# A change to a kernel

A Trainium2 kernel in raw Bass. Each change is traced through the code before it is run; then its result is given, and at the end why.

## The inputs

From the reference program:

~~~python
kernel_name = 'mk_gnn_preln_d1_gnn_r8_8262ed'
_drawn_inputs = setup_inputs
def setup_inputs(seed: int=0):
    np.random.seed(seed)
    _w = jnp.asarray
    def _rec_inputs():
        import jax
        import jax.numpy as jnp
        _gk = jax.random.key(seed)
        x = -0.0002117 + 1 * jax.random.normal(jax.random.fold_in(_gk, 1), (6250, 512), jnp.float32)
        src = jax.random.randint(jax.random.fold_in(_gk, 2), (100000,), 0, 6250, jnp.int32)
        dst = jax.random.randint(jax.random.fold_in(_gk, 3), (100000,), 0, 6250, jnp.int32)
        _o = jnp.argsort(dst, stable=True)
        src = src[_o]
        dst = dst[_o]
        return (x, src, dst)
    x, src, dst = _rec_inputs()
    def _L0_gnn_setup():
        import jax, jax.numpy as jnp
        import numpy as np
        N = 6250
        E = 20000
        D = 512
        H = 512
        NEG_SLOPE = 0.01
        def _cheb_norm(src, dst, n):
            deg = jax.ops.segment_sum(jnp.ones((src.shape[0],), jnp.float32), src, num_segments=n)
            dinv = jnp.where(deg > 0, jax.lax.rsqrt(jnp.maximum(deg, 1.0)), 0.0)
            return -dinv[src] * dinv[dst]
        def _cheb_conv(x, src, dst, norm, W0, W1, b):
            def prop(h):
                return jax.ops.segment_sum(h[src] * norm[:, None], dst, num_segments=x.shape[0])
            out = x @ W0
            tx1 = prop(x)
            out = out + tx1 @ W1
            return out + b
        def _layer_norm(x, gamma, beta, eps=1e-05):
            mu = jnp.mean(x, axis=-1, keepdims=True)
            var = jnp.mean(jnp.square(x - mu), axis=-1, keepdims=True)
            return (x - mu) * jax.lax.rsqrt(var + eps) * gamma + beta
        key = jax.random.key(seed)
        ks = jax.random.split(key, 8)
        s_in = 1.0 / np.sqrt(D)
        s_h = 1.0 / np.sqrt(H)
        x = jax.random.normal(ks[0], (N, D), jnp.float32)
        edge_index = jax.random.randint(ks[1], (2, E), 0, N, dtype=jnp.int64)
        return {'x': x, 'W1_0': jax.random.normal(ks[2], (D, H), jnp.float32) * s_in, 'W1_1': jax.random.normal(ks[3], (D, H), jnp.float32) * s_in, 'b1': jnp.zeros((H,), jnp.float32), 'gamma': jnp.ones((H,), jnp.float32), 'beta': jnp.zeros((H,), jnp.float32), 'W2_0': jax.random.normal(ks[4], (H, H), jnp.float32) * s_h, 'W2_1': jax.random.normal(ks[5], (H, H), jnp.float32) * s_h, 'b2': jnp.zeros((H,), jnp.float32), 'edge_index': edge_index}
    _L0_gnn_all = _L0_gnn_setup()
    _L0_gnn_in = {k: v for k, v in _L0_gnn_all.items() if k in ('W1_0', 'W1_1', 'b1', 'gamma', 'beta', 'W2_0', 'W2_1', 'b2')}
    del _L0_gnn_all
    return {'x': x, 'src': src, 'dst': dst, 'L0_gnn_W1_0': _L0_gnn_in['W1_0'], 'L0_gnn_W1_1': _L0_gnn_in['W1_1'], 'L0_gnn_b1': _L0_gnn_in['b1'], 'L0_gnn_gamma': _L0_gnn_in['gamma'], 'L0_gnn_beta': _L0_gnn_in['beta'], 'L0_gnn_W2_0': _L0_gnn_in['W2_0'], 'L0_gnn_W2_1': _L0_gnn_in['W2_1'], 'L0_gnn_b2': _L0_gnn_in['b2']}
def setup_inputs(seed=0):
    import zlib
    import numpy as np
    out = dict(_drawn_inputs(seed))
    spreads = {'L0_gnn_b1': (0.0, 0.1),
     'L0_gnn_gamma': (1.0, 0.2),
     'L0_gnn_beta': (0.0, 0.1),
     'L0_gnn_b2': (0.0, 0.1)}
    factors = {}
    for name, (base, spread) in spreads.items():
        noise = np.random.default_rng([zlib.crc32(name.encode()), seed]).standard_normal(out[name].shape)
        drawn = base * np.exp(spread * noise) if base else spread * noise
        out[name] = jnp.asarray(drawn.astype(out[name].dtype))
    for name, factor in factors.items():
        out[name] = (out[name] * factor).astype(out[name].dtype)
    return out
~~~

## The kernel

This version passes the check below. Parts that the changes do not touch are left out, as marked.

~~~python
from contextlib import ExitStack
import concourse.bass as bass
from concourse import mybir
F32 = mybir.dt.float32
F32R = mybir.dt.float32r
I32 = mybir.dt.int32
U32 = mybir.dt.uint32
BF16 = mybir.dt.bfloat16
ALU = mybir.AluOpType
ACT = mybir.ActivationFunctionType
AX_X = mybir.AxisListType.X
P = 128
EPS = 1e-5
SLOPE = 0.01
class Count:
    def __init__(self, sem, base=0):
        self.sem, self.base, self.n = sem, base, 0
    def add(self, instruction):
        instruction.then_inc(self.sem, 1)
        self.n += 1
    def settle(self, engine):
        engine.wait_ge(self.sem, self.base + self.n)
def gnn_kernel(nc, x, src, dst, W10, W11, b1, gamma, beta, W20, W21, b2, out):
    N, D = x.shape
    E = src.shape[0]
    KC = D // P
    TR = 125
    NT = N // TR
    XH = 5
    NH = NT // XH
    GJ = 10
    NG = NT // GJ
    TA = 112
    EP = 125
    EC = E // EP
    HC = EC // NT
    SLOTS = 15
    CAP = SLOTS * P
    STRIDE = 1892
    NC = 53
    LAST = 110
    BASE_MAX = N - P
    STATIC = 120
    SPLIT = (0, 1, 2, 3, 6, 7, 9, 10, 14)
    NS = len(SPLIT)
    NBUF = 9
    NB = 3
    GW = 5
    TILE_SHIFT = 22
    TILE_MUL = -(-2**TILE_SHIFT // NT)
    assert NT * TR == N and NT == GJ * NG and NT == XH * NH and GJ % XH == 0 and EP * EC == E and HC * NT == EC
    assert HC % 2 == 0 and NT % 2 == 0 and NC % 2 == 1 and NS % NB == 0 and SLOTS % GW == 0
    assert (NC - 2) * STRIDE + CAP < E and (NC - 1) * STRIDE + CAP >= E and STATIC * (NC - 2) + P >= N - LAST
    for node in range(N):
        exact = node * TILE_MUL
        for near in (exact * (1 - 2.0**-23), exact * (1 + 2.0**-23)):
            assert int(near) >> TILE_SHIFT == node // NT and near < 2**31
    table = [nc.dram_tensor(f"table{n}", [N, D], F32, kind="Internal").ap() for n in range(2)]
    node_scales = nc.dram_tensor("node_scales", [N, 4], F32, kind="Internal").ap()
    ctx = ExitStack()
    with ctx:
        def sb(name, shape, dt=F32):
            return ctx.enter_context(nc.sbuf_tensor(name, shape, dt))
        def sem(name):
            return ctx.enter_context(nc.semaphore(name))
        arena = sb("arena", [P, NT * D])
        nodes = arena[0:TR, :].rearrange("p (t n) -> p t n", n=D)
        def room(first, count):
            return arena[:, first * D:(first + count) * D].rearrange("p (c n) -> p c n", n=D)
        rows = [room(u * SLOTS, SLOTS) for u in range(2)]
        weights_2 = [room(2 * SLOTS + k * KC, KC) for k in range(2)]
# ... lines 72 to 75 left out
        stage, txs, txT = [room(at_own + 4 + n, 1)[:, 0, :] for n in range(3)]
        gen_rows = room(at_own + 7, 1)[0:EP, 0, :]
        assert at_own + 8 <= NT
        high = [sb(f"high{a}", [P, D], F32R)[:, :] for a in range(NBUF)]
        low = [sb(f"low{a}", [P, D], F32R)[:, :] for a in range(NBUF)]
# ... lines 81 to 91 left out
        loc_now = sb("loc_now", [P, 2, SLOTS])
        src_i = sb("src_i", [EP, EC], I32)
        dst_f = sb("dst_f", [EP, EC])
        work = sb("work", [P, XH + 2, D])
        node_vec = sb("node_vec", [TR, 12, NT])
        scal_all = sb("scal_all", [TR, NT, 4])
        scal = sb("scal", [P, NC * 4])
# ... lines 99 to 105 left out
        nxt_i = sb("nxt_i", [EP, 1], I32)
# ... lines 107 to 112 left out
        base_i = sb("base_i", [1, NC], I32)
# ... lines 114 to 121 left out
        room_d = weights_1[1][:, :, :].rearrange("p a b -> p (a b)")
        rhot = room_c[0:EP, 0:TR * HC].bitcast(BF16).rearrange("p (u g n c) -> p u g n c", u=2, n=TR, c=2)
        qhot = room_d[0:EP, 0:NT * HC].bitcast(BF16).rearrange("p (u g n c) -> p u g n c", u=2, n=NT, c=2)
        r_b = room_d[0:EP, NT * HC:NT * HC + EC // 2].bitcast(BF16)
        q_b = room_d[0:EP, NT * HC + EC // 2:NT * HC + EC].bitcast(BF16)
        iota_n = room_d[0:EP, NT * HC + EC:NT * HC + EC + TR].bitcast(BF16).rearrange("p (n c) -> p n c", c=2)
        junk = work[0:TR, 0:XH, :].rearrange("p a b -> p (a b)").bitcast(BF16).rearrange("p (j n) -> p j n", n=D)
        scratch = work[0:EP, XH:XH + 2, :].rearrange("p a b -> p (a b)")
        tmp1 = scratch[:, 0:EC].bitcast(I32)
        sortcmp = scratch[:, 0:EC]
        dst_i = dst_f[:, :].bitcast(I32)
        dst_slots = loc_all[:, :].bitcast(I32)
        ps = [ctx.enter_context(nc.psum_tensor(f"ps{n}", [P, 512], F32)) for n in range(8)]
        tx_ps, tr_ps, mm_ps, high_ps = [ps[0], ps[1]], ps[2], [ps[3], ps[4]], [ps[5], ps[6], ps[7]]
        hist_ps, misc_ps = ps[5], ps[6]
        s_src, s_dst, s_nxt, s_edges = sem("src_in"), sem("dst_in"), sem("nxt_in"), sem("chunk_edges_in")
        s_w = [sem(f"w{L}_in") for L in range(2)]
        s_vec = sem("bias_gamma_beta_in")
        s_iota = sem("iota_done")
        s_const = sem("constants_done")
        s_setup = sem("setup_steps")
        s_x = [sem(f"x_in{h}") for h in range(NH)]
        s_sums, s_mean, s_ssq = sem("row_sums_ready"), sem("mean_ready"), sem("row_squares_ready")
# ... lines 145 to 148 left out
        s_deg1, s_sqdeg = sem("deg_ready"), sem("sqrt_deg_ready")
        s_scales, s_scal_out = sem("node_scales_ready"), sem("node_scales_out")
        s_norm, s_ha, s_hd = sem("norm_ready"), sem("scalar_h_ready"), sem("vector_h_ready")
        s_viol, s_violsum = sem("viol_ready"), sem("viol_in_psum")
        s_base, s_basesum, s_flag = sem("base_ready"), sem("base_in_psum"), sem("flag_ready")
        s_idx, s_dsts = sem("edge_src_in"), sem("edge_dst_in")
        s_loc = sem("loc_ready")
        s_tab = sem("table0_out")
        s_gath = [[sem(f"slot_rows_in{u}_{c}") for c in range(SLOTS)] for u in range(2)]
        s_pass, s_dpass, s_apass = sem("pool_passed"), sem("vector_passed"), sem("scalar_passed")
        s_idxc = sem("idx_copied")
        s_locc = sem("loc_copied")
        s_hot = sem("hot_ready")
        s_slot = sem("slot_summed")
        s_tx = sem("tx_in_psum")
        s_txs = sem("txs_ready")
        s_t1, s_txT = sem("txT_in_psum"), sem("txT_ready")
        s_own = [sem(f"own_rows_in{u}") for u in range(2)]
        s_scal = sem("scales_in")
        s_t2, s_ownT = sem("ownT_in_psum"), sem("ownT_ready")
        s_do, s_d1 = sem("own_dense_done"), sem("dense_in_psum")
        s_epi = sem("epilogue_steps")
        s_evar, s_estd = sem("epi_var_ready"), sem("epi_std_ready")
        s_hips, s_high, s_low = sem("high_in_psum"), sem("high_ready"), sem("low_ready")
        s_h1 = sem("h1_ready")
        s_slope, s_hs1 = sem("sloped_ready"), sem("hs1_ready")
        s_tab1 = sem("table1_out")
        s_xr = [sem(f"residual_in{u}") for u in range(2)]
        s_res = sem("residual_added")
        s_fin = sem("out_ready")
        s_out = sem("out_out")
# ... lines 180 to 184 left out
        def col(a, t):
            return a[:, bass.ds(t, 1)]
        def split_no(L, i, c):
            return (L * NC + i) * NS + SPLIT.index(c)
        def last_use(L, i, a):
            if a >= NBUF:
                return (L * NC + i + 2) * SLOTS + SPLIT[a - NBUF] + 1
            before = max(b for b in range(NS) if b % NBUF == a)
            return (L * NC + i + 1) * SLOTS + SPLIT[before] + 1
        def scale(i, n):
            return scal[:, bass.ds(i * 4 + n, 1)]
        def use_no(L, u, h):
            return L * ((NC + 1) // 2 if u == 0 else NC // 2) + h
        def hot_of(u, c):
            return hots[:, (u * SLOTS + c) * P:(u * SLOTS + c + 1) * P]
        K_EPI = 5
        def chunks_of(engine, step):
            step(0, 0, 0)
            step(1, 1, 0)
            with engine.Fori(0, NC // 2 - 2) as k:
                step(2 * k + 2, 0, k + 1)
                step(2 * k + 3, 1, k + 1)
            for i in range(NC - 3, NC):
                step(i, i % 2, i // 2)
        def at_least(i, n):
            return not isinstance(i, int) or i >= n
        def at_most(i, n):
            return not isinstance(i, int) or i <= n
        @block.sync
        def _(sp):
            x_rows = x.rearrange("(p t) n -> p t n", t=NT)
            table_rows = table[0].rearrange("(p t) n -> p t n", t=NT)
            parts = ((0, TA), (TA, TR))
            sp.dma_start(src_i[:, :], src.rearrange("(p c) -> p c", p=EP)).then_inc(s_src, 16)
            for h in range(NH):
                for n0, n1 in parts:
                    sp.dma_start(nodes[n0:n1, h * XH:(h + 1) * XH, :],
                                 x_rows[n0:n1, h * XH:(h + 1) * XH, :]).then_inc(s_x[h], 16)
            def edge_slots(array, target, s):
                sp.dma_start(target[:, 0:(NC - 1) * SLOTS].rearrange("p (k c) -> p k c", c=SLOTS),
                             bass.AP(array.tensor, 0, [[SLOTS, P], [STRIDE, NC - 1], [1, SLOTS]])).then_inc(s, 16)
                sp.dma_start(target[:, (NC - 1) * SLOTS:NC * SLOTS],
                             array[E - CAP:E].rearrange("(p c) -> p c", c=SLOTS)).then_inc(s, 16)
            edge_slots(dst, dst_slots, s_dsts)
            edge_slots(src, idx_all, s_idx)
            sp.wait_ge(s_scales, 1)
            sp.dma_start(node_scales.rearrange("(p t) c -> p (t c)", t=NT),
                         scal_all[:, :, :].rearrange("p t c -> p (t c)")).then_inc(s_scal_out, 16)
            for h in range(NH):
                sp.wait_ge(s_ha, 3 * (h + 1))
                sp.wait_ge(s_hd, 2 * (h + 1))
                for n0, n1 in parts:
                    sp.dma_start(table_rows[n0:n1, h * XH:(h + 1) * XH, :],
                                 nodes[n0:n1, h * XH:(h + 1) * XH, :]).then_inc(s_tab, 16)
            for k, w in enumerate((W10, W11)):
                sp.dma_start(weights[0][k][:, :, :], w.rearrange("(k p) n -> p k n", p=P)).then_inc(s_w[0], 16)
            def first_node(i):
                return sp.value_load(base_i[0:1, bass.ds(i, 1)], min_val=0, max_val=BASE_MAX)
            def load_own(L, i, u):
                sp.dma_start(own[u], table[L][bass.ds(first_node(i), P), :]).then_inc(s_own[u], 16)
            def load_residual(i, u):
                sp.dma_start(xin[u], x[bass.ds(first_node(i), P), :]).then_inc(s_xr[u], 16)
            def store_chunk(array, i, s):
                if isinstance(i, int) and i == NC - 1:
                    sp.dma_start(array[N - LAST:N, :], stage[P - LAST:P, :]).then_inc(s, 16)
                else:
                    sp.dma_start(array[bass.ds(first_node(i), P), :], stage).then_inc(s, 16)
            sp.wait_ge(s_base, 1)
            sp.wait_ge(s_tab, 2 * 16 * NH)
            for L in range(2):
                if L == 1:
                    sp.wait_ge(s_tab1, 16 * (NC + 1))
                load_own(L, 0, 0)
                load_own(L, 1, 1)
                if L == 0:
                    for target, array in ((bias1, b1), (gam, gamma), (bet, beta), (bias2, b2)):
                        sp.dma_start(target, array.partition_broadcast(P)).then_inc(s_vec, 16)
                else:
                    load_residual(0, 0)
                    load_residual(1, 1)
                sp.wait_ge(s_t2, L * NC + 1)
                load_own(L, 2, 0)
                sp.wait_ge(s_t2, L * NC + 2)
                load_own(L, 3, 1)
                if L == 0:
                    for k, w in enumerate((W20, W21)):
                        sp.dma_start(weights[1][k], w.rearrange("(k p) n -> p k n", p=P)).then_inc(s_w[1], 16)
                array, s, s_ready = (out, s_out, s_fin) if L else (table[1], s_tab1, s_hs1)
                def done(i, u):
                    if at_most(i, NC - 5):
                        sp.wait_ge(s_t2, L * NC + i + 3)
                        load_own(L, i + 4, u)
                    sp.wait_ge(s_ready, i + 3)
                    store_chunk(array, i, s)
                    if L == 1 and at_most(i, NC - 3):
                        load_residual(i + 2, u)
                with sp.Fori(0, NC // 2 - 2) as k:
                    done(2 * k, 0)
                    done(2 * k + 1, 1)
                for i in range(NC - 5, NC):
                    done(i, i % 2)
            sp.wait_ge(s_out, 16 * (NC + 1))
        @block.gpsimd
        def _(pool):
            nc.gpsimd.iota(iota_i[:, :], pattern=[[1, P]], base=0, channel_multiplier=0).then_inc(s_iota, 1)
            nc.gpsimd.iota(part_i[:, :], pattern=[[1, 1]], base=0, channel_multiplier=1).then_inc(s_iota, 1)
            bad = {}
            def gather_chunk(L, i, u):
                n = L * NC + i
                pool.wait_ge(s_idxc, n + 1)
                for c in range(SLOTS):
                    if c % GW == 0:
                        pool.wait_ge(s_slot, n * SLOTS + c + GW)
                        pool.sem_inc(s_pass, 1)
                    nc.gpsimd.indirect_dma_start(
                        out=rows[u][:, c, :], out_offset=None, in_=table[L][:, :],
                        in_offset=bass.IndirectOffsetOnAxis(ap=idx_now[:, u, c:c + 1].bitcast(U32), axis=0),
                    ).then_inc(s_gath[u][c], 16)
                with pool.If(bad["pool"] > 0):
                    with pool.Fori(0, EC) as e:
                        m = n * EC + e
                        pool.wait_ge(s_gmm, m + 1)
                        nc.gpsimd.tensor_copy(gen_idx[:, :], src_i[:, bass.ds(e, 1)]).then_inc(s_gidx, 1)
                        pool.wait_ge(s_gidx, m + 1)
                        pool.sem_inc(s_pass, 1)
                        nc.gpsimd.indirect_dma_start(
                            out=gen_rows, out_offset=None, in_=table[L][:, :],
                            in_offset=bass.IndirectOffsetOnAxis(ap=gen_idx[:, 0:1].bitcast(U32), axis=0),
                        ).then_inc(s_ggath, 16)
                    pool.wait_ge(s_gmm, (n + 1) * EC + 1)
                    pool.sem_inc(s_pass, 1)
                    nc.gpsimd.inc_swdge_sem([s_ggath], [16 * EC], mode="sub")
                    pool.sem_inc(s_greset, 1)
            pool.wait_ge(s_base, 1)
            pool.wait_ge(s_scal_out, 16)
            with pool.Fori(0, NC) as i:
                first = pool.value_load(base_i[0:1, bass.ds(i, 1)], min_val=0, max_val=BASE_MAX)
                pool.dma_start(scal[:, bass.ds(i * 4, 4)],
                               node_scales[bass.ds(first, P), :]).then_inc(s_scal, 16)
            pool.wait_ge(s_flag, 1)
            bad["pool"] = pool.value_load(flag_i[0:1, 0:1], min_val=0, max_val=1)
            pool.wait_ge(s_tab, 2 * 16 * NH)
            for L in range(2):
                if L == 1:
                    pool.wait_ge(s_tab1, 16 * (NC + 1))
                with pool.Fori(0, NC // 2) as k:
                    gather_chunk(L, 2 * k, 0)
                    gather_chunk(L, 2 * k + 1, 1)
                gather_chunk(L, NC - 1, 0)
        @block.scalar
        def _(act):
            act.dma_start(dst_i, dst.rearrange("(p c) -> p c", p=EP)).then_inc(s_dst, 16)
            act.wait_ge(s_setup, 1)
            with nc.allow_non_contiguous_dma(reason="single edges of the edge list"):
                act.dma_start(nxt_i[0:EP - 1, :],
                              dst[EC:E].rearrange("(p c) -> p c", c=EC)[:, 0:1]).then_inc(s_nxt, 16)
                act.dma_start(edge_i[0:1, 0, 0:NC - 2],
                              dst[0:(NC - 2) * STRIDE].rearrange("(k c) -> c k", c=STRIDE)[STRIDE - 1:STRIDE, :]
                              ).then_inc(s_edges, 16)
                act.dma_start(edge_i[0:1, 0, NC - 2:NC - 1],
                              dst[E - CAP - 1:E - CAP].rearrange("(k c) -> k c", c=1)).then_inc(s_edges, 16)
                act.dma_start(edge_i[0:1, 1, 0:NC - 2],
                              dst[CAP:CAP + (NC - 2) * STRIDE].rearrange("(k c) -> c k", c=STRIDE)[0:1, :]
                              ).then_inc(s_edges, 16)
                act.dma_start(edge_i[0:1, 1, NC - 2:NC - 1],
                              dst[CAP + (NC - 2) * STRIDE:CAP + (NC - 2) * STRIDE + 1].rearrange("(k c) -> k c", c=1)
                              ).then_inc(s_edges, 16)
            def row_sums(g):
                for j in range(GJ):
                    t = g * GJ + j
                    if j % XH == 0:
                        act.wait_ge(s_x[t // XH], 32)
                    last = nc.scalar.activation(nodes[:, t, :], nodes[:, t, :], ACT.Copy, accum_out=col(row_sum, t))
                last.then_inc(s_sums, 1)
            def row_squares(g):
                act.wait_ge(s_mean, g + 1)
                if g:
                    act.wait_ge(s_ssq, g)
                for j in range(GJ):
                    t = g * GJ + j
                    last = nc.scalar.activation(junk[:, j, :], nodes[:, t, :], ACT.Square, bias=col(nmean, t),
                                                accum_out=col(row_ssq, t))
                last.then_inc(s_ssq, 1)
            def take_stds(g):
                act.wait_ge(s_var, g + 1)
                nc.scalar.activation(row_std[:, g * GJ:(g + 1) * GJ], row_veps[:, g * GJ:(g + 1) * GJ],
                                     ACT.Sqrt).then_inc(s_std, 1)
# ... lines 372 to 374 left out
                    row_sums(g + 1)
                row_squares(g)
                if g >= 1:
                    take_stds(g - 1)
            take_stds(NG - 1)
            act.wait_ge(s_deg1, 1)
            nc.scalar.activation(sqdeg, deg1, ACT.Sqrt).then_inc(s_sqdeg, 1)
            act.wait_ge(s_norm, 1)
            for h in range(NH):
                for t in range(h * XH, h * XH + 3):
                    nc.scalar.activation(nodes[:, t, :], nodes[:, t, :], ACT.Relu, bias=col(bias_all, t),
                                         scale=col(scale_all, t)).then_inc(s_ha, 1)
            def copy_idx(L, i, u):
                nc.scalar.copy(idx_now[:, u, :], idx_all[:, bass.ds(i * SLOTS, SLOTS)]).then_inc(s_idxc, 1)
            def make_high(L, i, u, h, which):
                for c in which:
                    a = SPLIT.index(c)
                    s = split_no(L, i, c)
                    act.wait_ge(s_gath[u][c], 16 * (use_no(L, u, h) + 1))
                    if not isinstance(s, int) or s >= NB:
                        act.wait_ge(s_low, s - NB + 1)
                    nc.scalar.copy(high_ps[a % NB][:, :].bitcast(F32R), rows[u][:, c, :]).then_inc(s_hips, 1)
                    act.wait_ge(s_slot, last_use(L, i, a))
                    nc.scalar.copy(high[a % NBUF], rows[u][:, c, :]).then_inc(s_high, 1)
            def take_tx(L, i, u):
                n = L * NC + i
                act.wait_ge(s_tx, n + 1)
                act.wait_ge(s_t1, n + 1)
                act.sem_inc(s_apass, 1)
                nc.scalar.activation(txs, tx_ps[u][:, :], ACT.Copy, scale=scale(i, 0)).then_inc(s_txs, 1)
            def copy_txT(L, i):
                n = L * NC + i
                act.wait_ge(s_t1, n + 2)
                act.wait_ge(s_d1, n + 1)
                nc.scalar.copy(txT, tr_ps[:, :]).then_inc(s_txT, 1)
            def copy_own(L, i, u):
                n = L * NC + i
                act.wait_ge(s_t2, n + 1)
                if L == 1 and not at_least(i, 1):
                    act.wait_ge(s_do, n + 1)
                elif at_least(i, 2) or L == 1:
                    act.wait_ge(s_do, n)
                nc.scalar.copy(ownT[u], tr_ps[:, :]).then_inc(s_ownT, 1)
            def take_std(i):
                act.wait_ge(s_evar, i + 1)
                nc.scalar.activation(std[:, 0:1], veps[:, 0:1], ACT.Sqrt).then_inc(s_estd, 1)
            def make_sloped(i, u):
                act.wait_ge(s_h1, i + 1)
                if at_least(i, 1):
                    act.wait_ge(s_hs1, i + 2)
                act.sem_inc(s_apass, 1)
                nc.scalar.activation(sloped, mm_ps[u][:, :], ACT.Copy, scale=scale(i, 3)).then_inc(s_slope, 1)
            def layer(L):
                def act_step(i, u, h):
                    def highs(a0, a1):
                        make_high(L, i, u, h, SPLIT[a0:a1])
                    highs(0, 2)
                    copy_own(L, i, u)
                    if L == 0 and at_least(i, 2):
                        take_std(i - 2)
                    highs(2, 4)
                    if L == 0 and at_least(i, 2):
                        make_sloped(i - 2, u)
                    highs(4, 6)
                    if at_least(i, 1):
                        if L == 0 and isinstance(i, int) and i == 1:
                            act.wait_ge(s_scal, 16 * NC)
                        take_tx(L, i - 1, 1 - u)
                    highs(6, 8)
                    if at_least(i, 1):
                        copy_txT(L, i - 1)
                    highs(8, NS)
                    if at_most(i, NC - 3):
                        for c in range(SLOTS):
                            if c not in SPLIT:
                                act.wait_ge(s_gath[u][c], 16 * (use_no(L, u, h) + 1))
                        copy_idx(L, i + 2, u)
                copy_idx(L, 0, 0)
                copy_idx(L, 1, 1)
# ... lines 454 to 470 left out
        def _(dve):
            setup = Count(s_setup)
            dve.sem_inc(s_hist, 2)
            dve.sem_inc(s_slot, 2 * SLOTS)
# ... lines 475 to 482 left out
            dve.sem_inc(s_out, 16)
            setup.add(nc.vector.memset(nxt_i[:, :], N))
            setup.add(nc.vector.memset(ones[:, :], 1.0))
            setup.add(nc.vector.memset(ones_row[:, :], 1.0))
            setup.add(nc.vector.memset(zeros_b[:, :], 0.0))
            setup.add(nc.vector.memset(scal_all[:, :, :], 0.0))
            setup.add(nc.vector.memset(chunk_f[:, :, :], 0.0))
            dve.wait_ge(s_iota, 2)
            setup.add(nc.vector.tensor_copy(iota_f[:, :], iota_i[:, :]))
            setup.add(nc.vector.tensor_copy(part_f[:, :], part_i[:, :]))
            setup.settle(dve)
            nc.vector.tensor_scalar(ident[:, :], iota_f[:, :], part_f[:, 0:1], None,
                                    ALU.is_equal).then_inc(s_const, 1)
            def edge_ids():
                dve.wait_ge(s_src, 16)
                setup.add(nc.vector.tensor_scalar(tmp1, src_i[:, :], float(TILE_MUL), None, ALU.mult))
                setup.settle(dve)
                setup.add(nc.vector.tensor_single_scalar(tmp1, tmp1, TILE_SHIFT, ALU.logical_shift_right))
                setup.settle(dve)
                setup.add(nc.vector.tensor_copy(r_b, tmp1))
                setup.add(nc.vector.scalar_tensor_tensor(out=q_b, in0=tmp1, scalar=-float(NT), in1=src_i[:, :],
                                                         op0=ALU.mult, op1=ALU.add))
                setup.add(nc.vector.tensor_copy(iota_n, iota_f[0:EP, 0:TR].unsqueeze(2).to_broadcast([EP, TR, 2])))
                setup.settle(dve)
            def order():
                dve.wait_ge(s_dst, 16)
                setup.add(nc.vector.tensor_copy(dst_f[:, :], dst_i))
                dve.wait_ge(s_nxt, 16)
                setup.add(nc.vector.tensor_copy(viol[:, 1:2], nxt_i[:, :]))
                setup.settle(dve)
                setup.add(nc.vector.tensor_tensor(sortcmp[:, 0:EC - 1], dst_f[:, 0:EC - 1], dst_f[:, 1:EC],
                                                  ALU.is_gt))
                setup.add(nc.vector.tensor_tensor(sortcmp[:, EC - 1:EC], dst_f[:, EC - 1:EC], viol[:, 1:2],
                                                  ALU.is_gt))
                setup.settle(dve)
                nc.vector.reduce_max(viol[:, 0:1], sortcmp, AX_X).then_inc(s_viol, 1)
            def bases():
                K = NC - 1
                begin, end, after = chunk_f[:, 0, :], chunk_f[:, 1, 0:K], chunk_f[:, 2, 0:K]
                width, clipped, fixed = chunk_f[:, 3, 0:K], chunk_f[:, 4, :], chunk_f[:, 5, :]
                dve.wait_ge(s_edges, 64)
                setup.add(nc.vector.tensor_copy(begin[:, 1:NC], edge_i[:, 0, :]))
                setup.add(nc.vector.tensor_copy(after, edge_i[:, 1, :]))
                setup.settle(dve)
                setup.add(nc.vector.tensor_scalar(begin[:, 1:NC], begin[:, 1:NC], 1.0, None, ALU.add))
                setup.settle(dve)
                setup.add(nc.vector.tensor_copy(end[:, 0:K - 1], begin[:, 1:K]))
                setup.add(nc.vector.memset(end[:, K - 1:K], float(N - LAST)))
                setup.settle(dve)
                setup.add(nc.vector.tensor_tensor(width, end, begin[:, 0:K], ALU.subtract))
                setup.add(nc.vector.tensor_tensor(flags[:, K:2 * K], end, after, ALU.is_gt))
                setup.add(nc.vector.tensor_scalar(flags[:, 2 * K:3 * K], begin[:, 0:K], float(BASE_MAX), None,
                                                  ALU.is_gt))
                setup.add(nc.vector.tensor_scalar(flags[:, 3 * K:3 * K + 1], begin[:, K:NC], float(N - LAST), None,
                                                  ALU.is_gt))
                setup.add(nc.vector.tensor_scalar_min(clipped[:, 0:K], begin[:, 0:K], float(BASE_MAX)))
                setup.add(nc.vector.memset(clipped[:, K:NC], float(BASE_MAX)))
                setup.add(nc.vector.tensor_scalar(fixed, iota_f[0:1, 0:NC], float(STATIC), float(BASE_MAX), ALU.mult,
                                                  ALU.min))
                setup.settle(dve)
                setup.add(nc.vector.tensor_scalar(flags[:, 0:K], width, float(P), None, ALU.is_gt))
                dve.wait_ge(s_violsum, 1)
                setup.add(nc.vector.tensor_copy(flags[:, 3 * K + 1:3 * K + 2], misc_ps[0:1, 128:129]))
                setup.add(nc.vector.tensor_tensor(fixed, fixed, clipped, ALU.subtract))
                setup.settle(dve)
                setup.add(nc.vector.reduce_max(flag_f[:, 0:1], flags[:, :], AX_X))
                setup.settle(dve)
                setup.add(nc.vector.tensor_scalar(flag_f[:, 1:2], flag_f[:, 0:1], 0.0, None, ALU.is_gt))
                setup.settle(dve)
                nc.vector.tensor_copy(flag_i[:, :], flag_f[:, 1:2]).then_inc(s_flag, 1)
                setup.add(nc.vector.scalar_tensor_tensor(out=begin, in0=fixed, scalar=flag_f[:, 1:2], in1=clipped,
                                                         op0=ALU.mult, op1=ALU.add))
                setup.settle(dve)
                nc.vector.tensor_copy(base_i[:, :], begin).then_inc(s_base, 1)
            def hist_hots(t, u):
                columns = bass.ds(t * HC, HC)
                dve.wait_ge(s_hist, t + 1)
                for to, n, ids in ((rhot, TR, r_b), (qhot, NT, q_b)):
                    nc.vector.tensor_tensor(
                        to[:, u], iota_n[:, 0:n, :].unsqueeze(1).to_broadcast([EP, HC // 2, n, 2]),
                        ids[:, columns].rearrange("p (g c) -> p g c", c=2).unsqueeze(2).to_broadcast(
                            [EP, HC // 2, n, 2]), ALU.is_equal).then_inc(s_hhot, 1)
            def of_group(a, g):
                return a[:, g * GJ:(g + 1) * GJ]
            def group_mean(g):
                dve.wait_ge(s_sums, g + 1)
                nc.vector.tensor_scalar(of_group(nmean, g), of_group(row_sum, g), -1.0 / D, None,
                                        ALU.mult).then_inc(s_mean, 1)
            def group_var(g):
                dve.wait_ge(s_ssq, g + 1)
                nc.vector.tensor_scalar(of_group(row_veps, g), of_group(row_ssq, g), 1.0 / D, EPS, ALU.mult,
                                        ALU.add).then_inc(s_var, 1)
            def group_rstd(g):
                dve.wait_ge(s_std, g + 1)
                nc.vector.reciprocal(of_group(rstd, g), of_group(row_std, g)).then_inc(s_rstd, 1)
            edge_ids()
            MEAN_AT, VAR_AT, RSTD_AT = (12, 20, 28, 36, 44), (20, 28, 36, 44, 48), (28, 36, 44, 48, 50)
            for t in range(NT):
                hist_hots(t, t % 2)
                if t == 34:
                    order()
                if t == 39:
                    bases()
                for g in range(NG):
                    if MEAN_AT[g] == t:
                        group_mean(g)
                    if VAR_AT[g] == t:
                        group_var(g)
                    if RSTD_AT[g] == t:
                        group_rstd(g)
            group_rstd(NG - 1)
            post = Count(s_post)
            dve.wait_ge(s_histend, 1)
            nc.vector.tensor_scalar_max(deg1, hist_ps[0:TR, 0:NT], 1.0).then_inc(s_deg1, 1)
            post.add(nc.vector.tensor_scalar(hasdeg, hist_ps[0:TR, 0:NT], 0.0, None, ALU.is_gt))
            dve.wait_ge(s_sqdeg, 1)
            post.add(nc.vector.reciprocal(dinv, sqdeg))
# ... lines 600 to 628 left out
            dve.wait_ge(s_flag, 1)
            bad = dve.value_load(flag_i[0:1, 0:1], min_val=0, max_val=1)
            def copy_loc(L, i, u):
                n = L * NC + i
                if isinstance(i, int) and i == 0:
                    dve.wait_ge(s_slot, (L * NC + 2) * SLOTS)
                else:
                    dve.wait_ge(s_slot, (n + 1) * SLOTS)
                nc.vector.tensor_copy(loc_now[:, u, :], loc_all[:, bass.ds(i * SLOTS, SLOTS)]).then_inc(s_locc, 1)
                dve.wait_ge(s_locc, n + 1)
            def hots_of(u, first, end):
                for c in range(first, end):
                    nc.vector.tensor_scalar(hot_of(u, c), iota_f[:, :], loc_now[:, u, c:c + 1], None,
                                            ALU.is_equal).then_inc(s_hot, 1)
            def make_low(L, i, u, c):
                a = SPLIT.index(c)
                dve.wait_ge(s_hips, split_no(L, i, c) + 1)
                dve.wait_ge(s_slot, last_use(L, i, a))
                nc.vector.tensor_tensor(low[a % NBUF], rows[u][:, c, :], high_ps[a % NB][:, :],
                                        ALU.subtract).then_inc(s_low, 1)
            def general(L, i):
                n = L * NC + i
                with dve.If(bad > 0):
                    with dve.Fori(0, EC) as e:
                        m = n * EC + e
                        dve.wait_ge(s_gmm, m + 1)
                        nc.vector.tensor_tensor(gen_loc[:, :], dst_f[:, bass.ds(e, 1)],
                                                base_f[0:EP, bass.ds(i, 1)], ALU.subtract).then_inc(s_gloc, 1)
                        dve.wait_ge(s_gloc, m + 1)
                        nc.vector.tensor_scalar(gen_hot[:, :], iota_f[0:EP, :], gen_loc[:, 0:1], None,
                                                ALU.is_equal).then_inc(s_ghot, 1)
# ... lines 660 to 675 left out
            def norm1(i, u, epi):
                dve.wait_ge(s_estd, i + 1)
                epi.add(nc.vector.reciprocal(veps[:, 1:2], std[:, 0:1]))
                epi.settle(dve)
                nc.vector.scalar_tensor_tensor(out=mm_ps[u][:, :], in0=mm_ps[u][:, :], scalar=veps[:, 1:2],
                                               in1=bet, op0=ALU.mult, op1=ALU.add).then_inc(s_h1, 1)
                assert epi.n == K_EPI
            def finish1(i, u):
                dve.wait_ge(s_slope, i + 1)
                dve.wait_ge(s_tab1, 16 * (i + 1))
                dve.sem_inc(s_dpass, 1)
                nc.vector.scalar_tensor_tensor(out=stage, in0=mm_ps[u][:, :], scalar=scale(i, 2), in1=sloped,
                                               op0=ALU.mult, op1=ALU.max).then_inc(s_hs1, 1)
            def finish2(i, u, h):
                dve.wait_ge(s_d1, NC + i + 2)
                dve.wait_ge(s_xr[u], 16 * (h + 1))
                dve.sem_inc(s_dpass, 1)
                nc.vector.scalar_tensor_tensor(out=mm_ps[u][:, :], in0=mm_ps[u][:, :], scalar=scale(i, 1),
                                               in1=xin[u], op0=ALU.mult, op1=ALU.add).then_inc(s_res, 1)
                dve.wait_ge(s_res, i + 1)
                dve.wait_ge(s_out, 16 * (i + 1))
                nc.vector.tensor_tensor(stage, mm_ps[u][:, :], bias2, ALU.add).then_inc(s_fin, 1)
# ... lines 698 to 700 left out
                    def lows(a0, a1):
                        for c in SPLIT[a0:a1]:
                            make_low(L, i, u, c)
                    def next_hots(c0, c1):
                        if more:
                            hots_of(1 - u, c0, c1)
# ... lines 707 to 748 left out
        def _(pe):
            def transposes(to, source):
                for k in range(KC):
                    last = nc.tensor.transpose(to[:, k * P:(k + 1) * P], source[:, k * P:(k + 1) * P], ident[:, :])
                return last
            def dense(to, source, w, start, stop):
                for k in range(KC):
                    last = nc.tensor.matmul(to[:, :], source[:, k * P:(k + 1) * P], w[:, k, :],
                                            start=start and k == 0, stop=stop and k == KC - 1)
                return last
            def histogram(t, u):
                pe.wait_ge(s_hhot, 2 * t + 2)
                for c in range(HC):
                    last = nc.tensor.matmul(hist_ps[0:TR, 0:NT], rhot[:, u, c // 2, :, c % 2],
                                            qhot[:, u, c // 2, :, c % 2], start=False, stop=False)
                last.then_inc(s_hist, 1)
            pe.wait_ge(s_const, 1)
            nc.tensor.matmul(hist_ps[:, 0:NT], zeros_b[:, 0:P], zeros_b[:, 0:NT], start=True, stop=False)
            for t in range(36):
                histogram(t, t % 2)
            pe.wait_ge(s_viol, 1)
            nc.tensor.matmul(misc_ps[0:1, 128:129], viol[:, 0:1], ones[0:EP, 0:1], start=True,
                             stop=True).then_inc(s_violsum, 1)
            for t in range(36, 42):
                histogram(t, t % 2)
            pe.wait_ge(s_base, 1)
            nc.tensor.matmul(misc_ps[:, 192:192 + NC], ones_row[:, :], chunk_f[:, 0, :], start=True,
                             stop=True).then_inc(s_basesum, 1)
            with pe.Fori(21, NT // 2) as k:
                histogram(2 * k, 0)
                histogram(2 * k + 1, 1)
            nc.tensor.matmul(hist_ps[:, 0:NT], zeros_b[:, 0:P], zeros_b[:, 0:NT], start=False,
                             stop=True).then_inc(s_histend, 1)
            pe.wait_ge(s_flag, 1)
            bad = pe.value_load(flag_i[0:1, 0:1], min_val=0, max_val=1)
            zero_row = zeros_b[:, 0:1].to_broadcast([P, D])
            def close(L, i, u):
                n = L * NC + i
                with pe.If(bad > 0):
                    pe.wait_ge(s_greset, n + 1)
                    nc.tensor.matmul(tx_ps[u][:, :], zeros_b[:, :], zero_row, start=True, stop=False)
                    with pe.Fori(0, EC) as e:
                        m = n * EC + e
                        pe.wait_ge(s_ggath, 16 * (e + 1))
                        pe.wait_ge(s_ghot, m + 1)
                        nc.tensor.matmul(tx_ps[u][:, :], gen_hot[:, :], gen_rows, start=False,
                                         stop=False).then_inc(s_gmm, 1)
# ... lines 796 to 798 left out
            def transpose_tx(L, i):
                pe.wait_ge(s_txs, L * NC + i + 1)
                if at_most(i, NC - 2):
                    pe.wait_ge(s_ownT, L * NC + i + 2)
                transposes(tr_ps, txs).then_inc(s_t1, 1)
            def transpose_own(L, i, u, h):
                if at_least(i, 2):
                    pe.wait_ge(s_txT, L * NC + i - 1)
                elif i == 1:
                    pe.wait_ge(s_ownT, L * NC + 1)
                elif L == 1:
                    pe.wait_ge(s_txT, NC)
                pe.wait_ge(s_own[u], 16 * (use_no(L, u, h) + 1))
                transposes(tr_ps, own[u]).then_inc(s_t2, 1)
            def dense_own(L, i, u):
                pe.wait_ge(s_fin if L else s_hs1, i + 1)
                pe.wait_ge(s_ownT, L * NC + i + 1)
                dense(mm_ps[u], ownT[u], weights[L][0], True, False).then_inc(s_do, 1)
            def dense_tx(L, i, u):
                pe.wait_ge(s_txT, L * NC + i + 1)
                dense(mm_ps[u], txT, weights[L][1], False, True).then_inc(s_d1, 1)
            def layer(L):
                def slots(i, u, h, c0, c1):
                    n = L * NC + i
                    for c in range(c0, c1):
                        hot = hot_of(u, c)
                        pe.wait_ge(s_hot, n * SLOTS + c + 1)
                        if c in SPLIT:
                            a = SPLIT.index(c)
                            pe.wait_ge(s_high, split_no(L, i, c) + 1)
                            nc.tensor.matmul(tx_ps[u][:, :], hot, high[a % NBUF], start=c == 0, stop=False)
                            pe.wait_ge(s_low, split_no(L, i, c) + 1)
                            last = nc.tensor.matmul(tx_ps[u][:, :], hot, low[a % NBUF], start=False, stop=c == SLOTS - 1)
                        else:
                            pe.wait_ge(s_gath[u][c], 16 * (use_no(L, u, h) + 1))
                            last = nc.tensor.matmul(tx_ps[u][:, :], hot.bitcast(F32), rows[u][:, c, :],
                                                    start=c == 0, stop=c == SLOTS - 1)
# ... lines 836 to 853 left out
                dense_tx(L, NC - 1, 0)
            pe.wait_ge(s_w[0], 32)
            layer(0)
            pe.wait_ge(s_w[1], 32)
            pe.wait_ge(s_hs1, NC + 2)
            layer(1)
_INS = ['x', 'src', 'dst', 'L0_gnn_W1_0', 'L0_gnn_W1_1', 'L0_gnn_b1', 'L0_gnn_gamma', 'L0_gnn_beta',
        'L0_gnn_W2_0', 'L0_gnn_W2_1', 'L0_gnn_b2']
def kernel(**inputs):
# ... lines 863 to 868 left out
    for name in _INS:
        a = _np.ascontiguousarray(inputs[name])
        arrays[f"in_{name}_dram"] = a
        args.append(nc.dram_tensor(f"in_{name}_dram", a.shape, _mybir.dt.from_np(a.dtype), kind="ExternalInput").ap())
    shape = inputs['x'].shape
    args.append(nc.dram_tensor("out_0_dram", shape, _mybir.dt.from_np(_np.dtype("float32")),
# ... lines 875 to 879 left out
~~~

## The check

Each version is built for the chip and then run in the instruction-level simulator with its race detector on. The run must end, and the outputs must be finite and agree with the reference within bounds. A version can fail by a data race, a semaphore race, a deadlock, NaN or inf, wrong values, a read of memory that it has not written, or a refusal by the build. The simulator fills memory that was never written with NaN and refuses most reads of bytes that still belong to an earlier tile.

## Change 1, to the kernel above

~~~diff
--- before.py
+++ after.py
@@ -45,6 +45,7 @@
     NS = len(SPLIT)
     NBUF = 9
     NB = 3
+    HALF = (NC + 1) // 2
     GW = 5
     TILE_SHIFT = 22
     TILE_MUL = -(-2**TILE_SHIFT // NT)
@@ -215,7 +216,11 @@
             x_rows = x.rearrange("(p t) n -> p t n", t=NT)
             table_rows = table[0].rearrange("(p t) n -> p t n", t=NT)
             parts = ((0, TA), (TA, TR))
-            sp.dma_start(src_i[:, :], src.rearrange("(p c) -> p c", p=EP)).then_inc(s_src, 16)
+            src_rows = src.rearrange("(p c) -> p c", p=EP)
+            for n0, n1 in parts:
+                sp.dma_start(src_i[n0:n1, :], src_rows[n0:n1, :]).then_inc(s_src, 16)
+            sp.wait_ge(s_dst, 32)
+            sp.wait_ge(s_edges, 64)
             for h in range(NH):
                 for n0, n1 in parts:
                     sp.dma_start(nodes[n0:n1, h * XH:(h + 1) * XH, :],
@@ -317,7 +322,7 @@
                     pool.sem_inc(s_greset, 1)
             pool.wait_ge(s_base, 1)
             pool.wait_ge(s_scal_out, 16)
-            with pool.Fori(0, NC) as i:
+            with pool.Fori(0, HALF) as i:
                 first = pool.value_load(base_i[0:1, bass.ds(i, 1)], min_val=0, max_val=BASE_MAX)
                 pool.dma_start(scal[:, bass.ds(i * 4, 4)],
                                node_scales[bass.ds(first, P), :]).then_inc(s_scal, 16)
@@ -333,11 +338,7 @@
                 gather_chunk(L, NC - 1, 0)
         @block.scalar
         def _(act):
-            act.dma_start(dst_i, dst.rearrange("(p c) -> p c", p=EP)).then_inc(s_dst, 16)
-            act.wait_ge(s_setup, 1)
             with nc.allow_non_contiguous_dma(reason="single edges of the edge list"):
-                act.dma_start(nxt_i[0:EP - 1, :],
-                              dst[EC:E].rearrange("(p c) -> p c", c=EC)[:, 0:1]).then_inc(s_nxt, 16)
                 act.dma_start(edge_i[0:1, 0, 0:NC - 2],
                               dst[0:(NC - 2) * STRIDE].rearrange("(k c) -> c k", c=STRIDE)[STRIDE - 1:STRIDE, :]
                               ).then_inc(s_edges, 16)
@@ -349,6 +350,12 @@
                 act.dma_start(edge_i[0:1, 1, NC - 2:NC - 1],
                               dst[CAP + (NC - 2) * STRIDE:CAP + (NC - 2) * STRIDE + 1].rearrange("(k c) -> k c", c=1)
                               ).then_inc(s_edges, 16)
+                act.wait_ge(s_setup, 1)
+                act.dma_start(nxt_i[0:EP - 1, :],
+                              dst[EC:E].rearrange("(p c) -> p c", c=EC)[:, 0:1]).then_inc(s_nxt, 16)
+            dst_rows = dst.rearrange("(p c) -> p c", p=EP)
+            for n0, n1 in ((0, TA), (TA, EP)):
+                act.dma_start(dst_i[n0:n1, :], dst_rows[n0:n1, :]).then_inc(s_dst, 16)
             def row_sums(g):
                 for j in range(GJ):
                     t = g * GJ + j
@@ -384,6 +391,12 @@
                 for t in range(h * XH, h * XH + 3):
                     nc.scalar.activation(nodes[:, t, :], nodes[:, t, :], ACT.Relu, bias=col(bias_all, t),
                                          scale=col(scale_all, t)).then_inc(s_ha, 1)
+            act.wait_ge(s_base, 1)
+            act.wait_ge(s_scal_out, 16)
+            with act.Fori(HALF, NC) as i:
+                first = act.value_load(base_i[0:1, bass.ds(i, 1)], min_val=0, max_val=BASE_MAX)
+                act.dma_start(scal[:, bass.ds(i * 4, 4)],
+                              node_scales[bass.ds(first, P), :]).then_inc(s_scal, 16)
             def copy_idx(L, i, u):
                 nc.scalar.copy(idx_now[:, u, :], idx_all[:, bass.ds(i * SLOTS, SLOTS)]).then_inc(s_idxc, 1)
             def make_high(L, i, u, h, which):
@@ -494,7 +507,7 @@
             nc.vector.tensor_scalar(ident[:, :], iota_f[:, :], part_f[:, 0:1], None,
                                     ALU.is_equal).then_inc(s_const, 1)
             def edge_ids():
-                dve.wait_ge(s_src, 16)
+                dve.wait_ge(s_src, 32)
                 setup.add(nc.vector.tensor_scalar(tmp1, src_i[:, :], float(TILE_MUL), None, ALU.mult))
                 setup.settle(dve)
                 setup.add(nc.vector.tensor_single_scalar(tmp1, tmp1, TILE_SHIFT, ALU.logical_shift_right))
@@ -579,9 +592,9 @@
             MEAN_AT, VAR_AT, RSTD_AT = (12, 20, 28, 36, 44), (20, 28, 36, 44, 48), (28, 36, 44, 48, 50)
             for t in range(NT):
                 hist_hots(t, t % 2)
-                if t == 34:
+                if t == 5:
                     order()
-                if t == 39:
+                if t == 9:
                     bases()
                 for g in range(NG):
                     if MEAN_AT[g] == t:
@@ -764,17 +777,17 @@
                 last.then_inc(s_hist, 1)
             pe.wait_ge(s_const, 1)
             nc.tensor.matmul(hist_ps[:, 0:NT], zeros_b[:, 0:P], zeros_b[:, 0:NT], start=True, stop=False)
-            for t in range(36):
+            for t in range(7):
                 histogram(t, t % 2)
             pe.wait_ge(s_viol, 1)
             nc.tensor.matmul(misc_ps[0:1, 128:129], viol[:, 0:1], ones[0:EP, 0:1], start=True,
                              stop=True).then_inc(s_violsum, 1)
-            for t in range(36, 42):
+            for t in range(7, 12):
                 histogram(t, t % 2)
             pe.wait_ge(s_base, 1)
             nc.tensor.matmul(misc_ps[:, 192:192 + NC], ones_row[:, :], chunk_f[:, 0, :], start=True,
                              stop=True).then_inc(s_basesum, 1)
-            with pe.Fori(21, NT // 2) as k:
+            with pe.Fori(6, NT // 2) as k:
                 histogram(2 * k, 0)
                 histogram(2 * k + 1, 1)
             nc.tensor.matmul(hist_ps[:, 0:NT], zeros_b[:, 0:P], zeros_b[:, 0:NT], start=False,
~~~

### Trace

1. Inventory, in diff order.
 - `HALF = (NC + 1) // 2` = 27, a new constant.
 - Sync queue: the `src_i` load splits into rows 0:112 and 112:125, each adding 16 to `s_src`. New waits `s_dst >= 32` and `s_edges >= 64` stand before the `nodes` loads.
 - Pool: the `scal` loop covers chunks 0..26 instead of 0..52.
 - Scalar: the single `dst_i` load leaves the front. Four `edge_i` loads go first, then `s_setup`, the `nxt_i` load, and two `dst_i` loads, each adding 16 to `s_dst`.
 - Scalar: a new loop loads `scal` for chunks 27..52, after waits on `s_base` and `s_scal_out`.
 - Vector: `edge_ids` waits `s_src >= 32`; `order()` moves from t=34 to t=5 and `bases()` from t=39 to t=9.
 - Tensor: the `s_viol` matmul moves after 7 histograms and the `s_base` matmul after 12; the loop starts at 6.

2. `src_i` split. `parts` is (0,112),(112,125) and EP is 125, so both pieces cover all rows. The only printed early reader is `edge_ids`, behind `dve.wait_ge(s_src, 32)`. Two loads add exactly 32, so the wait needs both in full. Later pool reads of `src_i` come after `s_base`, which vector raises long after `edge_ids`. This one is sound.

3. Do the new sync waits make a cycle? Sync needs `s_dst` 32 and `s_edges` 64. Scalar issues four edge loads (4 × 16 = 64) with no wait before them, then needs `s_setup >= 1`. Vector's first `setup.add` is `memset(nxt_i[:, :], N)`, which depends on no load. Scalar then issues `nxt_i` and both `dst_i` pieces before `row_sums` waits on `s_x`. Nothing there needs `nodes`, so sync proceeds.

4. `nxt_i`: the memset of all rows precedes the load of rows 0:124 through `s_setup >= 1`, whose first increment is that memset on vector's in-order queue. The printed setup writes no `edge_i` bytes, so its loads moving ahead of `s_setup` meets no printed writer; the allocation line of `edge_i` is left out.

5. `scal` split. Pool loads 27 chunks and scalar 26, 53 in all; each adds 16 to `s_scal`. Scalar waits `s_scal >= 16 * NC` = 848, which is the full total, so no subset of increments can meet it. The column ranges `i*4..i*4+3` are disjoint across the queues. Scalar's read of `base_i` follows `s_base >= 1`, and its read of `node_scales` follows `s_scal_out >= 16`. Sync issues that store after `s_scales`, before it waits on `s_ha`, so scalar standing there is not a cycle. Vector's own wait on `s_scal`, if it has one, is in lines left out.

6. Histogram order. Vector adds 2 to `s_hist` at the start, so `hist_hots(t)` needs t-1 histograms finished.
 - t=0 and 1 need none; t=5 needs histograms 0..3. Tensor does 0..6 before `s_viol`. Histogram 6 needs `s_hhot` 14, from `hist_hots(6)`, which follows `order()`; `order()` itself waits on nothing from tensor. So `s_viol` rises, then tensor issues `s_violsum`.
 - `bases()` at t=9: `hist_hots(9)` needs histograms 0..7; tensor runs 7 after the viol matmul. `bases()` needs `s_violsum`, already issued.
 - Tensor histograms 10 and 11 need hots that vector makes after `bases()`. Then `s_base` is already raised.
 - The loop from k=6 covers 12,13 through 48,49 with NT=50. Total 50, no gap or repeat.
 No cycle appears. `misc_ps` and `hist_ps` are ps[6] and ps[5], separate banks.

7. Scratch reuse by the early `order()`: `sortcmp` shares bytes with `tmp1`. `edge_ids` ends with `setup.settle(dve)`, covering the last `tmp1` readers. `junk` is `work[0:TR, 0:XH, :]` and `scratch` starts at XH, so scalar's squares touch other bytes.

8. Which wait guards `dst_i` now? `order()` is unchanged by any hunk apart from its call time: `dve.wait_ge(s_dst, 16)` then `setup.add(nc.vector.tensor_copy(dst_f[:, :], dst_i))`. The diff raised `s_src` to 32 but left this at 16. `s_dst` is now raised by two loads, rows 0:112 and 112:125, to 32.

9. Could another line order the second load before that copy? Vector's earlier waits by t=5 are `s_iota`, `s_src`, `s_hist` and setup settles. None depends on `s_dst`. `s_nxt >= 16` comes after the copy, and concerns a different load. Sync's `s_dst >= 32` reaches vector first through `nodes`, `s_x`, `s_sums`, and the first `group_mean` is at t=12. So nothing closes it.

10. What can meet 16? The Trainium skill's page on DMA says each engine of a transfer posts its own +1, that an HWDGE load on k engines gets 16-k immediately, and that two DMAs in flight on one semaphore can fill a wait before either has landed. Rows 0:112 use k=16. Rows 112:125 number 13; the column count per row is 800, and the slowest dimension 13 gives k=13, so 3 arrive at once. Thirteen +1s of the first load plus those 3 make 16 with neither load complete. Queue order on scalar does not help, since that page says completion is not FIFO.

11. Consequence: the wait is ambiguous, and the copy then reads and writes (`dst_i` is a bitcast of `dst_f`) bytes that the loads may still write. Both a semaphore fault and a data race follow from one missing update. The wait comes before the copy.

12. Weighing. Steps 2 to 7 close on their printed lines. Step 8 is structural: two unordered increments of 16 and a wait at half their sum, whatever the timing. The wait itself is met first, so the forecast is a semaphore race, with a data race on `dst_f` as the second reading and wrong values only if neither were detected.

Verdict before the run: it fails with a semaphore race (chance of passing: 4 in 100).

### Result

The version failed with a semaphore race.

~~~text
SemaphoreRace: DVE (I-2755) waits for semaphore $101 dst_in >= 16, which can be met by Activation (I-1328) (incremented it to 16) and also by Activation (I-1329) (incremented it to 32): on hardware the wait may pass after either.
~~~

## Trying a fix

Step 8 of the trace already found this fault: `dst_in` is `s_dst`, the waiting DVE instruction is `dve.wait_ge(s_dst, 16)` in `order()`, and the two Activation instructions, reaching 16 and 32, are the loads of rows 0:112 and 112:125. The repair has to make that wait count both loads.

~~~diff
--- before.py
+++ after.py
@@ -519,5 +519,5 @@
                 setup.settle(dve)
             def order():
-                dve.wait_ge(s_dst, 16)
+                dve.wait_ge(s_dst, 32)
                 setup.add(nc.vector.tensor_copy(dst_f[:, :], dst_i))
                 dve.wait_ge(s_nxt, 16)
~~~

Two loads add exactly 32, so `dve.wait_ge(s_dst, 32)` passes only when both have landed, before the copy over the same bytes. Both are issued after `s_setup`, which the vector queue raises at its start, so no cycle arises. `s_src` and `s_edges` waits already match their totals. The remaining risk is a second fault hidden behind this one: the wait on `s_scal`, now fed from two queues, or the moved histogram steps. Chance of passing: 85 in 100.

The patched version stopped with an error in the simulator.

~~~text
RuntimeError: Attempt to update semaphore #189 scales_in but it's being used by a software dma
~~~

### A second try, on top of the first

The run shows that the first fault is gone: `dst_in` is no longer named, and another fault that it hid now shows. The message says that semaphore #189, `scales_in`, was updated while a software DMA uses it; it names no updating instruction. `s_scal` is raised by `pool.dma_start`, which generates its descriptors in software, and, since the change, also by `act.dma_start` in `act.Fori(HALF, NC)`, which is hardware-generated. That second loop set it off. The pool loads need a semaphore of their own. Step 5 places vector's own wait on `s_scal`, if it has one, in lines left out, likely for the same 848, so `s_scal` should still reach it. Scalar can wait for the pool's 27 * 16 = 432, then add 27 times 16 to the 26 * 16 = 416 of its own loads. No other printed semaphore is raised by DMAs of both kinds.

~~~diff
--- before.py
+++ after.py
@@ -167,4 +167,5 @@
         s_own = [sem(f"own_rows_in{u}") for u in range(2)]
         s_scal = sem("scales_in")
+        s_scal_pool = sem("pool_scales_in")
         s_t2, s_ownT = sem("ownT_in_psum"), sem("ownT_ready")
         s_do, s_d1 = sem("own_dense_done"), sem("dense_in_psum")
@@ -326,5 +327,5 @@
                 first = pool.value_load(base_i[0:1, bass.ds(i, 1)], min_val=0, max_val=BASE_MAX)
                 pool.dma_start(scal[:, bass.ds(i * 4, 4)],
-                               node_scales[bass.ds(first, P), :]).then_inc(s_scal, 16)
+                               node_scales[bass.ds(first, P), :]).then_inc(s_scal_pool, 16)
             pool.wait_ge(s_flag, 1)
             bad["pool"] = pool.value_load(flag_i[0:1, 0:1], min_val=0, max_val=1)
@@ -398,4 +399,7 @@
                 act.dma_start(scal[:, bass.ds(i * 4, 4)],
                               node_scales[bass.ds(first, P), :]).then_inc(s_scal, 16)
+            act.wait_ge(s_scal_pool, 16 * HALF)
+            for _ in range(HALF):
+                act.sem_inc(s_scal, 16)
             def copy_idx(L, i, u):
                 nc.scalar.copy(idx_now[:, u, :], idx_all[:, bass.ds(i * SLOTS, SLOTS)]).then_inc(s_idxc, 1)
~~~

Only pool DMAs now raise `s_scal_pool`, and `s_scal` takes scalar's DMAs and plain increments, a mix that `s_out` already has. Its total stays 848, reached only after all 53 loads. Pool waits only for `s_base` and `s_scal_out` before its loads, so scalar's new wait closes no cycle. The risks are a left-out wait on a partial count of `s_scal`, and a further fault not yet reached, in the reordered histogram or its left-out neighbours. Chance of passing: 80 in 100.

The patched version passed the check.

The run confirms both edits together, in the simulator only; the patched version was not run on a chip. The patch cures both faults but adds order: scalar waits for the pool's 432 before its first `copy_idx`, so those loads no longer overlap its first chunk. The 27 increments of `s_scal` keep it at the 848 that scalar's printed wait asks for, and that a vector wait guessed in left-out lines may need. Otherwise, two separate waits before the first `take_tx` would do, likely with no such increments.

## Why change 1 failed

The first rule, which the message applies, is that when DMA loads share a semaphore, an increment that a wait for at least a count does not count must be ordered after the wait or after the increments that it counts. At a count of 16, neither load is ordered after the wait or after the other load. Before the change a single load raised `s_dst`, so the wait in `order()` named that whole load. Sync's `sp.wait_ge(s_dst, 32)` orders the `nodes` loads, not vector's copy.

The second rule, from the second message, is that nothing but software DMAs may raise a semaphore while a software DMA uses it. Before the change only the pool's loads raised `s_scal` in the printed lines. For this second fault the run shows only the simulator's refusal, not harm on a chip.

A chip would be harmed by the first fault too. The Trainium skill's DMA page says an intermediate count does not tell which bytes have landed, and that two DMAs sharing a semaphore can fill a wait early. The copy `tensor_copy(dst_f[:, :], dst_i)` could then convert rows not yet loaded, and a later landing could overwrite converted ones, since `dst_i` is `dst_f` bitcast. Not run on a chip.

The trace in hindsight. The forecast was right. Step 8 decided it, and step 9 showed that no earlier vector wait closes it. Step 10's "Thirteen +1s of the first load plus those 3 make 16" recounts correctly under the skill's rule.

Step 5 counted 53 loads and 848 rightly, but did not ask whether loads of the pool and of scalar may share `s_scal`. The second message shows that they may not, so step 12's "Steps 2 to 7 close on their printed lines" does not hold for step 5. That fault lay behind the predicted one and left the verdict standing. Step 5 also allows for a wait of vector's own on `s_scal` in left-out lines; no run shown tests this, since the patched version keeps the total of 848. The data race of step 11 follows from the same wait as the semaphore race, but the run shows only the latter.

To carry over. When one DMA is split into several on the same semaphore, find every wait on that semaphore on every engine and raise each to the new total, or give each part a semaphore of its own and wait for each; here `s_src` was updated and `s_dst` in `order()` was not. When some of the pool's loads move to another engine's queue and others stay, do not let the two groups share a semaphore.
